# A change to a kernel

A Trainium2 kernel in raw Bass. Each change is traced through the code before it is run; then its result is given, and at the end why.

## The inputs

From the reference program:

~~~python
kernel_name = 'mk_prb_d1_jaxref_r8_b8db9f'
~~~

The reference program's inputs, by name, type and shape:

~~~text
L0_attn_x: float32 [4, 512, 256]
L0_attn_Wq: float32 [256, 256]
L0_attn_Wk: float32 [256, 16]
L0_attn_Wv: float32 [256, 16]
L0_attn_Wo: float32 [256, 256]
L0_attn_bo: float32 [256]
L0_ffn_router_w: float32 [256, 64]
L0_ffn_router_bias: float32 [64]
L0_ffn_wg: float32 [64, 256, 64]
L0_ffn_wu: float32 [64, 256, 64]
L0_ffn_wd: float32 [64, 64, 256]
L0_ffn_swg: float32 [2, 256, 256]
L0_ffn_swu: float32 [2, 256, 256]
L0_ffn_swd: float32 [2, 256, 256]
~~~

## The kernel

This version passes the check below. Parts that the changes do not touch are left out, as marked.

~~~python
import itertools
from contextlib import ExitStack
import numpy as np
import concourse.bass as bass
from concourse import mybir
B, L, D = 4, 512, 256
H, HD = 16, 16
ROT = HD // 4
WINDOW = 64
ROPE_BASE = 10000.0
MASKED = -1.0e9
E, F, TOPK = 64, 64, 4
S, HS = 2, 256
P = 128
NT = B * L // P
TPB = L // P
NC = D // P
QB = P // WINDOW
NBLK = NT * TOPK + E - 1
NQK = (H + 1) * HD
NPROJ = NQK + HD + E
# ... lines 22 to 26 left out
QROWS = 16
# ... lines 28 to 36 left out
def layout_constants():
# ... lines 38 to 63 left out
    for first in (True, False):
        e = np.zeros((2 * EDGE, NQG, P), np.float32)
        for u in range(NQG):
            lo = u % (WINDOW // QROWS) * QROWS
            e[:EDGE, u] = key[None, :] == lo + 1 + r[:, None]
            e[EDGE:, u] = key[None, :] == lo + 1 + WINDOW + r[:, None]
            none = (key <= lo) | (key >= lo + WINDOW + QROWS) | (first & (u < WINDOW // QROWS) & (key < WINDOW))
            e[:, u, none] = 0.0
            e[0, u, none] = e[EDGE, u, none] = 1.0
        edges.append(e.reshape(2 * EDGE, NQG * P))
    edge_rows = np.ascontiguousarray(np.concatenate([sees] + edges, 1))
    pack = lambda d: ({n: a.shape[1] for n, a in d.items()}, np.concatenate([np.asarray(a, np.float32) for a in d.values()], 1))
    w32, a32 = pack(f32)
    w16, a16 = pack(b16)
    to_b16 = lambda a: ((a.view(np.uint32) + 0x8000) >> 16).astype(np.uint16)
# ... lines 79 to 85 stand in the diff
    "stats moments var scaled rs normed biased route member totals_read rank_read slots rows "
    "q_left diag wslice shifted gate k_out k_near o_out max mpart max_out rden a_tok ah hs h y_out_dve expert_read with_x based sum "
    "v_fill fill prep roped k_split weights x_bo "
).split() + [f"fetched{T}" for T in range(NT - 1)] + [f"last_fetched{k}" for k in range(TOPK)]
# ... lines 90 to 105 left out
def build(nc, x, Wq, Wk, Wv, Wo, bo, router_w, router_bias, wg, wu, wd, swg, swu, swd, c32, c16, edges, w32, w16, out):
# ... lines 107 to 115 left out
    psum = ctx.enter_context(nc.psum_tensor("bank", [P, 8 * 512], f32))
    bank = [psum[:, i * 512:(i + 1) * 512] for i in range(8)]
# ... lines 118 to 120 left out
    wdn = sb("wdn", [P, E // 2 * D])
    xall = sb("xall", [P, NT * TOPK * D])
# ... lines 123 to 129 left out
    unread = sb("unread", [P, 1])
# ... lines 131 to 134 left out
    ident, identb = k32["ident"], k16["identb"]
# ... lines 136 to 146 left out
    diag, onesf = brow[:, 0:P], brow[:, P:2 * P]
    erow = sm.take(P)
    EG = 8
# ... lines 150 to 163 left out
    wproj = ar.take(NC * NPROJ).rearrange("p (c n) -> p c n", c=NC)
# ... lines 165 to 195 left out
    NX, NB, NY, NW = 8, 3, 6, 4
# ... lines 197 to 201 left out
    sg = [rg.take(P) for _ in range(NB)]
    yb = [rg.take(D) for _ in range(NY)]
    aTb = rg.take(NC * P).rearrange("p (c n) -> p c n", c=NC)
    ob = rg.take(D)
    XB = NT * TOPK
    x_half = [xall[:, c * P:] for c in range(NC)]
    wall_v = wall[:, :].rearrange("p (e n) -> p e n", n=WE)
    wdn_v = wdn[:, :].rearrange("p (j d) -> p j d", d=D)
    GN = GT * P
    af = Region(xall)
    wsh = af.take(NC * 2 * S * HS).rearrange("p (c g n f) -> p c g n f", c=NC, g=2, n=S)
    wshd = af.take(FC * D).rearrange("p (k d) -> p k d", k=FC)
    LATE_AT = af.o // D + E - 1
    acc = af.take(NT * D).rearrange("p (t d) -> p t d", t=NT)
    ACC_AT = af.o // D + E - 1
    hs = [af.take(FC * GN).rearrange("p (k n) -> p k n", k=FC) for _ in range(2)]
    th, ah = [af.take(GN) for _ in range(2)], [af.take(GN) for _ in range(2)]
    yk = wall[:, 0:NT * TOPK * D].rearrange("p (t k d) -> p t k d", t=NT, k=TOPK)
    out_t = out.rearrange("b (t p) d -> (b t) p d", p=P)
    small_bank = bank[6]
# ... lines 222 to 228 stand in the diff
        for g in range(NT // GT + 1):
            for k in range(FC):
                if g < NT // GT:
# ... lines 232 to 241 stand in the diff
    late_tile = lambda T, i: LATE_TILES[T][i] if T < len(LATE_TILES) else ()
    proj_bank = lambda T: bank[(5, 7, 4, 6)[T] if T < TPB else (5, 7)[T % 2] if T < 2 * TPB else 7]
    BUSY = 22
    on_dve = lambda i: i < XB and i % 3 == 2
    N_Y_ACT = sum(not on_dve(i) for i in range(NBLK))
    def y_copied(i):
# ... lines 248 to 254 stand in the diff
        def wide_free():
            if wide_reader:
                sem, n = wide_reader[-1]
                pe.wait_ge(sem, n)
        def small_free():
            if small_reader:
                sem, n = small_reader[-1]
                pe.wait_ge(sem, n)
        def transpose_x(T):
# ... lines 264 to 269 left out
            pe.transpose(bank[T % 2][:, 0:P], x_n[b][:, t, 0::NC], ident)
            pe.transpose(bank[T % 2][:, P:2 * P], x_n[b][:, t, 1::NC], ident).then_inc(s["x_T"], 1)
# ... lines 272 to 284 left out
        def project(T):
            if T == 0:
                pe.wait_ge(s["wproj"], LOADS["wproj"])
# ... lines 288 to 295 left out
            ins.then_inc(s["proj"], 1)
        def stack(T, i):
# ... lines 298 to 300 left out
            if i == 0:
                pe.wait_ge(s["q_part"], 3 * T + 3)
            if T == 0 and i == 0:
                pe.wait_ge(s["proj_qk"], TPB)
            if T or i:
                pe.wait_ge(s["q_out"], 2 * T + i)
# ... lines 307 to 309 left out
            ins.then_inc(s["q_T"], 1)
        def stack_k(T):
            pe.wait_ge(s["k_split"], T // TPB + 1)
            small_free()
            pe.transpose(small16[0:SROWS + MROWS, 0:P], ktok[:, T, :], identb).then_inc(s["k_T"], 1)
            small_reader.append((s["k_out"], T + 1))
        def maxima(T, w):
            if w == 0:
                pe.wait_ge(s["k_near"], T + 1)
                pe.wait_ge(s["q_out"], 2 * T + 2)
            if T == 0 and w == 0:
                pe.wait_ge(s["edges"], 3 * 16)
            for e in range(2):
                n = PER_T * T + 2 * w + e
                if n >= 2:
                    pe.wait_ge(s["max"], n - 1)
                for i in range(4):
                    u, g = 4 * w + 2 * e + i // 2, i % 2
                    at = u % 4 * QROWS + 1
                    ins = pe.matmul(bank[e][:, i * NEAR:(i + 1) * NEAR],
                                    qS[0:KROWS, T % NQ, u, 8 * g:8 * g + 8, :].rearrange("p h q -> p (h q)"),
                                    kN[0:KROWS, near_of(T), u, at:at + NEAR], start=True, stop=True)
                ins.then_inc(s["by_query"], 1)
        def place(T):
            pe.wait_ge(s["mpart"], 2 * T + 2)
            small_free()
            pe.transpose(small16[0:MROWS * H, 0:P], negmax[T % 2].rearrange("p m n -> p (m n)"),
                         identb).then_inc(s["max_T"], 1)
            small_reader.append((s["max_out"], T + 1))
        def scores(T, w, e):
            n = PER_T * T + 2 * w + e
            if w == 0 and e == 0:
                pe.wait_ge(s[f"placed{T % 2}"], (T // 2 + 1) * MROWS * 16)
            if n == 0:
                pe.wait_ge(s["rank_read"], 2)
            if n >= 2:
                pe.wait_ge(s["exp"], n - 1)
            for i in range(2):
                u = 4 * w + 2 * e + i
                ins = pe.matmul(bank[2 + e][:, i * 256:(i + 1) * 256], kN[0:KROWS, near_of(T), u, :],
                                qS[0:KROWS, T % NQ, u, :, :].rearrange("p h q -> p (h q)"), start=True, stop=True)
            ins.then_inc(s["by_key"], 1)
        def weigh(T, w):
            n = QB * T + w
            pe.wait_ge(s["exp"], 2 * n + 2)
            if w == 1:
                v = v0[:, T, :]
            else:
                v = v1[:, T, :]
                if T % TPB == 0:
                    pe.wait_ge(s[f"v1_{T // TPB}"], 32)
                if T:
                    pe.wait_ge(s["o_out"], T)
                else:
                    pe.wait_ge(s["proj_qk"], 2 * TPB - 1)
            by_head = probs[n % 2].rearrange("p (u h q) -> p u h q", u=4, h=H)
            for j in range(4):
                ins = pe.matmul(bank[5][32 * j:32 * j + 32, w * 256:(w + 1) * 256], v,
                                by_head[:, :, 4 * j:4 * j + 4, :].rearrange("p u h q -> p u (h q)"), start=True, stop=True)
            ins.then_inc(s["weighted"], 1)
        def tokens(T):
            pe.wait_ge(s["o_out"], T + 1)
            small_free()
            for g in range(4):
                ins = pe.transpose(small_bank[:, g * P:(g + 1) * P], oT[:, g, :], ident)
            ins.then_inc(s["o_T"], 1)
            small_reader.append((s["a_tok"], T + 1))
        def attention(T):
            pe.wait_ge(s["a_tok"], T + 1)
            for c in range(NC):
                ins = pe.transpose(small_bank[:, c * P:(c + 1) * P], a_tok[:, c * P:(c + 1) * P], ident)
            ins.then_inc(s["a_T"], 1)
            small_reader.append((s["aT"], T + 1))
        def project_out(T):
            if T == 0:
                pe.wait_ge(s["wo"], LOADS["wo"])
            pe.wait_ge(s["aT"], T + 1)
            wide_free()
            for c in range(NC):
                ins = pe.matmul(bank[7][:, 0:D], aTb[:, c, :], wo_sb[:, c, :], start=c == 0, stop=c == NC - 1)
            ins.then_inc(s["attended"], 1)
            wide_reader.append((s["with_x"], T + 1))
        def totals():
            small_free()
            for i in range(2):
                pe.wait_ge(s["member"], i + 1)
                for t in range(8):
                    ins = pe.matmul(small_bank[:, i * E:(i + 1) * E], k16["ones"], member[:, 8 * i + t, :],
                                    start=t == 0, stop=t == 7)
            ins.then_inc(s["totals"], 1)
            small_reader.append((s["totals_read"], 1))
        def rank(i):
# ... lines 402 to 405 left out
            ranks = bank[2 + i][:, :].rearrange("p (t e) -> p t e", e=E)
            pe.matmul(ranks, k16["before"], here, start=True, stop=False, skip_group_check=True)
            for t in range(7):
                pe.matmul(ranks[:, t + 1:, :], k16["ones"], member[:, 8 * i + t, :].unsqueeze(1).to_broadcast([P, 7 - t, E]),
                          start=False, stop=False, skip_group_check=True)
# ... lines 411 to 419 stand in the diff
            for n, (kind, i) in enumerate(shared_units()):
                o = banks[n % len(banks)]
                if reader[n % len(banks)]:
                    sem, at = reader[n % len(banks)]
                    pe.wait_ge(sem, at)
                if kind == "hidden":
                    g, k = divmod(i, FC)
                    ex, f0 = divmod(k * P, HS)
                    if i == 0:
                        pe.wait_ge(s["wsh"], LOADS["wsh"])
                    for half in range(2):
                        for c in range(NC):
                            ins = pe.matmul(o[:, half * GN:(half + 1) * GN], wsh[:, c, half, ex, f0:f0 + P],
                                            xnT[:, c, g * GN:(g + 1) * GN], start=c == 0, stop=c == NC - 1)
                    ins.then_inc(s["shared"], 1)
                    reader[n % len(banks)] = (s["hs"], i + 1)
                else:
# ... lines 437 to 440 left out
                    for k in range(FC):
                        ins = pe.matmul(o[:, 0:D], hs[T // GT % 2][:, k, t * P:(t + 1) * P], wshd[:, k, :], start=k == 0,
# ... lines 443 to 445 left out
        def turn(b):
            pe.wait_ge(s[f"xrow{b % NX}"], (b // NX + 1) * 16)
            if b >= 2:
# ... lines 449 to 460 stand in the diff
                pe.wait_ge(s["wslice"], 1)
            if i % 4 == 0 and i < NBLK:
                pe.load(block_reg[i // 4 % 2], wslice[0:1, 2, i:i + 4])
# ... lines 464 to 470 stand in the diff
            o = pe.snap(block_reg[i // 4 % 2][i % 4], min_val=0, max_val=(XB - 1) * D)
            for c in range(NC):
                ins = pe.matmul(bank[1 + i % NB][:, 0:P], wcur[i % NW][:, c * 2 * F:(c + 1) * 2 * F],
                                x_half[c][:, bass.ds(o, P)], start=c == 0, stop=c == NC - 1)
            ins.then_inc(s["up"], 1)
        down_reg = [[ctx.enter_context(pe.register(f"down{n}_{i}")) for i in range(4)] for n in range(2)]
        def find_down(i):
            if i % 4 == 0 and i < NBLK:
                pe.load(down_reg[i // 4 % 2], wslice[0:1, 1, i:i + 4])
        def down(i):
            if i == 0:
# ... lines 482 to 487 stand in the diff
                pe.wait_ge(sem, n)
            o = pe.snap(down_reg[i // 4 % 2][i % 4], min_val=0, max_val=(E // 2 - 1) * D)
            pe.matmul(y_bank(i), hT[i % NB], wdn[:, bass.ds(o, D)], start=True, stop=True).then_inc(s["down"], 1)
        busy()
        for T in range(NT):
# ... lines 493 to 499 left out
            if T == 13:
                stack_k(0)
            if T == 14:
# ... lines 503 to 512 stand in the diff
                stack(T + 1, 0)
            for t in late_tile(T, 1):
# ... lines 515 to 538 stand in the diff
            if T == EXPERT_ROW:
                expert_row()
            if T + 2 < NT:
# ... lines 542 to 567 stand in the diff
        act.dma_start(wproj[:, :, NQK + HD:], rows(router_w)).then_inc(s["router"], 16)
        def root(n):
            ts = slice(NORM[n][0] * TPB, (NORM[n][-1] + 1) * TPB)
            act.wait_ge(s["var"], n + 1)
            act.activation(newt[:, ts], var[:, ts], ACT.Sqrt).then_inc(s["root"], 1)
        def copy_xT(T):
            act.wait_ge(s["x_T"], T + 1)
            act.activation(xnT[:, :, T * P:(T + 1) * P], bank[T % 2][:, 0:D].rearrange("p (c n) -> p c n", c=NC),
                           ACT.Copy).then_inc(s["xT_out"], 1)
        def copy_qk(T):
            act.wait_ge(s["proj"], T + 1)
            act.activation(qkv[:, T, 0:NQK + HD], proj_bank(T)[:, 0:NQK + HD], ACT.Copy, scale=0.5).then_inc(s["proj_qk"], 1)
        def copy_logits(i):
            act.wait_ge(s["biased"], i + 1)
            act.activation(logit[:, 8 * i:8 * i + 8, :], bank[2 + i][:, :].rearrange("p (t e) -> p t e", e=E),
                           ACT.Copy).then_inc(s["logit"], 1)
        def cast(T, part):
            q, qt = qk[:, T, 0:H, :], qtok[T % 2]
            n, first = QPARTS.count(part), QPARTS.index(part)
            if part == 0:
                if T >= 2:
                    act.wait_ge(s["q_T"], 2 * (T - 2) + 2)
                act.wait_ge(s["roped"], T + 1)
            else:
                act.wait_ge(s["q_left"], 2 * T + part)
            source = q if part == 0 else rest[part - 1]
            act.activation(qt[:, :, first:first + n, :], source.unsqueeze(2).to_broadcast([P, H, n, HD]),
                           ACT.Copy).then_inc(s["q_part"], 1)
        def stack(T, i):
            act.wait_ge(s["q_T"], 2 * T + i + 1)
            if T >= NQ and i == 0:
                act.wait_ge(s["by_key"], XT(T - NQ))
            o = bank[4][:, :].bitcast(bf16).rearrange("p (h n) -> p h n", n=P)
            act.activation(qS[0:SROWS + MROWS, T % NQ, :, 8 * i:8 * i + 8, :].rearrange("p u h q -> p h u q"),
                           o[0:SROWS + MROWS].rearrange("p h (u q) -> p h u q", u=NQG), ACT.Copy).then_inc(s["q_out"], 1)
        def scores(T, w, e):
            n = QB * T + w
            if n >= 2 and e == 0:
                act.wait_ge(s["weighted"], n - 1)
            act.wait_ge(s["by_key"], 2 * n + e + 1)
            act.activation(probs[n % 2][:, e * 512:(e + 1) * 512], bank[2 + e][:, :], ACT.Exp).then_inc(s["exp"], 1)
        def attention(T):
            act.wait_ge(s["a_T"], T + 1)
            if T:
                act.wait_ge(s["attended"], T)
            act.activation(aTb, small_bank[:, 0:D].rearrange("p (c n) -> p c n", c=NC), ACT.Copy).then_inc(s["aT"], 1)
# ... lines 614 to 616 left out
        def shared():
            banks = [bank[i] for i in (0, 4, 7, 1, 2)]
            for n, (kind, i) in enumerate(shared_units()):
                if kind == "hidden":
                    act.wait_ge(s["shared"], i + 1)
                    if i >= 2:
# ... lines 623 to 642 stand in the diff
                act.wait_ge(s["h"], i - NB + 1)
            act.activation(sg[i % NB][0:F], bank[1 + i % NB][0:F, 0:P], ACT.Silu).then_inc(s["silu"], 1)
        def copy_y(i):
            if on_dve(i):
                return
            act.wait_ge(s["down"], i + 1)
            if i >= NY:
                act.wait_ge(s[f"y{i % NY}"], i // NY * 16)
            act.activation(yb[i % NY], y_bank(i), ACT.Copy).then_inc(s["y_out"], 1)
        act.wait_ge(s["v_fill"], 3)
        act.activation(unread[:, :], v1[:, 0, 0:1], ACT.Sqrt)
        root(0)
        for T in range(NT):
# ... lines 656 to 673 left out
                cast(1, 1)
            if T == 15:
                stack(0, 1)
# ... lines 677 to 684 stand in the diff
                cast(T + 2, 0)
            if T + 1 < NT:
                stack(T + 1, 0)
            for t in late_tile(T, 1):
                copy_qk(t)
            if T + 2 < NT:
# ... lines 691 to 701 stand in the diff
            for t in late_tile(T, 3):
                copy_qk(t)
            if T + 1 < NT:
# ... lines 705 to 726 stand in the diff
        shared()
    def vector(dve):
        rs_n = [0]
# ... lines 730 to 758 left out
        def stack(T):
            dve.wait_ge(s["k_T"], T + 1)
# ... lines 761 to 767 left out
        def near(T):
            there = [t for t in range(T) if near_of(t) == near_of(T)]
            if there:
                dve.wait_ge(s["by_key"], XT(there[-1]))
# ... lines 772 to 774 left out
            dve.tensor_copy(in_steps(to, (n * P, QB), (P + QROWS, n), (1, NEAR + 1)),
                            in_steps(of, (WINDOW, QB), (QROWS, n), (1, NEAR + 1))).then_inc(s["k_near"], 1)
        def leave(T, part):
            q, qt = qk[:, T, 0:H, :], qtok[T % 2]
            dve.wait_ge(s["q_part"], 3 * T + part + 1)
            if part:
                dve.wait_ge(s["q_left"], 2 * T + 1)
            dve.tensor_tensor(rest[part], q if part == 0 else rest[0], qt[:, :, QPARTS.index(part), :],
                              ALU.subtract).then_inc(s["q_left"], 1)
        def maxima(T, w):
            for e in range(2):
                dve.wait_ge(s["by_query"], PER_T * T + 2 * w + e + 1)
                dve.tensor_reduce(maxf[T % 2][:, w * 8 + 4 * e:w * 8 + 4 * e + 4],
                                  bank[e][:, 0:4 * NEAR].rearrange("p (g n) -> p g n", g=4), AX.X, ALU.max,
                                  negate=True).then_inc(s["max"], 1)
        def split(T):
            m, f = negmax[T % 2], maxf[T % 2]
            dve.wait_ge(s["max"], XT(T))
            if T >= 2:
                dve.wait_ge(s["max_T"], T - 1)
            dve.tensor_copy(m[:, 0, :], f).then_inc(s["mpart"], 1)
            dve.wait_ge(s["mpart"], 2 * T + 1)
            dve.tensor_tensor(m[:, 1, :], f, m[:, 0, :], ALU.subtract).then_inc(s["mpart"], 1)
        def place(T):
            dve.wait_ge(s["max_T"], T + 1)
            if T >= 2:
                dve.wait_ge(s[f"placed{T % 2}"], T // 2 * MROWS * 16)
            dve.tensor_copy(negmaxT[T % 2][0:MROWS * H, :], small16[0:MROWS * H, 0:P]).then_inc(s["max_out"], 1)
        def output(T):
            dve.wait_ge(s["weighted"], QB * T + 2)
            if T:
                dve.wait_ge(s["o_T"], T)
            dve.tensor_copy(oT.rearrange("p g (a q) -> p a g q", q=QROWS),
                            bank[5][:, :].rearrange("p (a g q) -> p a g q", g=4, q=QROWS)).then_inc(s["o_out"], 1)
        def tokens(T):
            o = small_bank[:, :].rearrange("p (j c) -> p j c", c=2 * HD)
            dve.wait_ge(s["o_T"], T + 1)
            if T:
                dve.wait_ge(s["a_T"], T)
            dve.reciprocal(rden.unsqueeze(2), o[:, :, HD:HD + 1]).then_inc(s["rden"], 1)
            dve.wait_ge(s["rden"], T + 1)
            dve.tensor_tensor(a_tok.rearrange("p (j c) -> p j c", c=HD), o[:, :, 0:HD],
                              rden.unsqueeze(2).to_broadcast([P, H, HD]), ALU.mult).then_inc(s["a_tok"], 1)
        def add_x(T):
            b, t = divmod(T, TPB)
            dve.wait_ge(s["attended"], T + 1)
            dve.wait_ge(s["x_bo"], b + 1)
# ... lines 822 to 827 stand in the diff
            ins.then_inc(s["route"], 1)
            dve.wait_ge(s["route"], route_n[0])
        over_k = lambda v: v.unsqueeze(2).to_broadcast([P, NT, TOPK])
        def routing():
# ... lines 832 to 834 left out
            chain(dve.memset(biased[:, :, E:], BEYOND))
            for i in range(2):
                ts = slice(8 * i, 8 * i + 8)
                dve.wait_ge(s["logits"], ts.stop)
                dve.tensor_tensor(biased[:, ts, 0:E], bank[2 + i][:, :].rearrange("p (t e) -> p t e", e=E),
                                  bias_sb[:, :].unsqueeze(1).to_broadcast([P, 8, E]), ALU.add).then_inc(s["biased"], 1)
                dve.wait_ge(s["biased"], i + 1)
                for t in range(8 * i, 8 * i + 8):
                    ins = dve.max(top8[:, t, :], biased[:, t, 0:E])
# ... lines 844 to 853 left out
            dve.tensor_copy(starts, small_bank[:, 0:2 * E].rearrange("p (i e) -> p i e", i=2)).then_inc(s["totals_read"], 1)
# ... lines 855 to 862 left out
            for i in range(2):
                ts = slice(8 * i, 8 * i + 8)
                dve.wait_ge(s["ranked"], i + 1)
                dve.tensor_tensor(lifted[:, ts, :], bank[2 + i][:, :].rearrange("p (t e) -> p t e", e=E),
                                  starts[:, i, :].unsqueeze(1).to_broadcast([P, 8, E]), ALU.add).then_inc(s["rank_read"], 1)
# ... lines 868 to 878 left out
            dve.memset(onesf, 1.0).then_inc(s["diag"], 1)
# ... lines 880 to 920 left out
            chain(dve.tensor_reduce(emax, gate[:, :, :], AX.X, ALU.add))
            chain(dve.reciprocal(emax, emax))
            dve.tensor_tensor(gate[:, :, :], gate[:, :, :], over_k(emax), ALU.mult).then_inc(s["gate"], 1)
# ... lines 924 to 930 stand in the diff
            chain(dve.tensor_scalar(halfmask[:, :], diag, k32["half"], None, ALU.is_equal))
            chain(dve.scalar_tensor_tensor(onesf, diag, -float(E // 2), erow, ALU.mult, ALU.add))
            yield
            chain(dve.tensor_scalar(wslice[0:1, 1, :], onesf[0:1, :], float(D), None, ALU.mult))
            chain(dve.scalar_tensor_tensor(diag[0:1, :], erow[0:1, :], -1.0, k16["ramp"][0:1, :], ALU.mult, ALU.add))
            chain(dve.tensor_scalar(diag[0:1, :], diag[0:1, :], float(NT * TOPK - 1), None, ALU.min))
            dve.tensor_scalar(wslice[0:1, 2, :], diag[0:1, :], float(D), None, ALU.mult).then_inc(s["wslice"], 1)
        def hidden(i):
            u = bank[1 + i % NB][F:P, 0:P]
            dve.wait_ge(s["silu"], i + 1)
            if i >= NB:
                dve.wait_ge(s["down"], i - NB + 1)
            for half in (slice(0, F), slice(F, P)):
                ins = dve.scalar_tensor_tensor(hT[i % NB][half], u, halfmask[half, i:i + 1], sg[i % NB][0:F],
                                               ALU.mult, ALU.mult)
            ins.then_inc(s["h"], 1)
        def copy_y(i):
            if not on_dve(i):
                return
            dve.wait_ge(s["down"], i + 1)
            if i >= NY:
                dve.wait_ge(s[f"y{i % NY}"], i // NY * 16)
            dve.tensor_copy(yb[i % NY], y_bank(i)).then_inc(s["y_out_dve"], 1)
        def shared():
            banks = [bank[i] for i in (0, 4, 7, 1, 2)]
            for n, (kind, i) in enumerate(shared_units()):
# ... lines 957 to 968 left out
                else:
# ... lines 970 to 973 left out
                    dve.tensor_tensor(acc[:, T, :], acc[:, T, :], o[:, 0:D], ALU.add).then_inc(s["based"], 1)
# ... lines 975 to 1005 left out
        route = routing()
        next(route)
        leave(1, 0)
        next(route)
        stack(0)
# ... lines 1011 to 1053 stand in the diff
        pool.memset(v0[:, :, HD:], 0.5).then_inc(s["v_fill"], 1)
        pool.memset(v1[:, :, :], 0.5).then_inc(s["v_fill"], 1)
        pool.wait_ge(s["v_fill"], 2)
        pool.memset(v1[0:WINDOW, :, 0:HD], 0.0).then_inc(s["v_fill"], 1)
# ... lines 1058 to 1115 left out
        def pick_weights(i):
# ... lines 1117 to 1119 left out
            if i < E and i % EG == 0:
                pool.wait_ge(s[f"w{i // EG}"], LOADS["w"])
            if i >= NW:
                pool.wait_ge(s["up"], i - NW + 1)
# ... lines 1124 to 1128 left out
        for T in range(TPB):
# ... lines 1130 to 1134 left out
        for b in range(B):
            pool.wait_ge(s["normed"], (b + 1) * TPB)
            pool.tensor_tensor(x_in[b], x_in[b], bo_sb.unsqueeze(1).to_broadcast([P, TPB, D]), ALU.add).then_inc(s["x_bo"], 1)
        slots = scatter()
        for T in range(NT):
# ... lines 1140 to 1145 left out
            else:
                for i in range(SCATTERED_AT(T)):
                    if i < 2:
                        pool.wait_ge(s["by_query"], PER_T * T + 2 * i + 2)
                    elif i == 2:
                        pool.wait_ge(s["by_key"], PER_T * (T - 1) + 3)
                    else:
                        pool.wait_ge(s["weighted"], QB * (T - 1) + i - 2)
                    next(slots, None)
                    next(pieces, None)
        for _ in slots:
# ... lines 1157 to 1159 left out
        pool.wait_ge(s["weights"], NBLK)
        for i in range(NBLK - NY, NBLK):
            pool.wait_ge(s[f"y{i % NY}"], (i // NY + 1) * 16)
        pool.wait_ge(s["up"], NBLK)
        pool.wait_ge(s["rows"], 1)
        for T in range(NT):
# ... lines 1166 to 1169 left out
    def sync(sp):
        def load_x(b):
            sp.dma_start(x_in[b], x_b[b]).then_inc(s[f"x{b}"], 16)
        def load_experts(groups):
            for i in groups:
                es = slice(i * EG, (i + 1) * EG)
                for g, w in enumerate((wg, wu)):
                    src = w[es].rearrange("e (p c) f -> p c e f", c=NC)
                    for c in range(NC):
                        n = (2 * c + g) * F
                        sp.dma_start(wall_v[:, es, n:n + F], src[:, c]).then_inc(s[f"w{i}"], 16)
# ... lines 1181 to 1184 left out
        for w, n in ((Wq, H * HD), (Wk, HD), (Wv, HD)):
            sp.dma_start(wproj[:, :, col:col + n], rows(w)).then_inc(s["wproj"], 16)
# ... lines 1187 to 1189 left out
        sp.dma_start(cb[:, :].bitcast(mybir.dt.uint16), c16).then_inc(s["c16"], 16)
        sp.dma_start(bias_sb[:, :], router_bias.partition_broadcast(P)).then_inc(s["bias"], 16)
        sp.dma_start(bo_sb, bo.partition_broadcast(P)).then_inc(s["bo"], 16)
# ... lines 1193 to 1196 left out
        sp.dma_start(b16_bits(qS[edge].rearrange("p a u h q -> p a (u h q)")), every(sees, NQ)).then_inc(s["edges"], 16)
        sp.dma_start(b16_bits(kN[edge, 0].rearrange("p u n -> p (u n)")), first).then_inc(s["edges"], 16)
        sp.dma_start(b16_bits(kN[edge, 1:].rearrange("p a u n -> p a (u n)")), every(others, 2)).then_inc(s["edges"], 16)
        sp.wait_ge(s["x3"], 16)
        heads = Wo.rearrange("(j g e) d -> g j e d", g=4, e=HD)
        for g in range(4):
            r = g % 2 * 4 * HD
            sp.dma_start(wo_sb[r:r + 4 * HD, g // 2, :], heads[g]).then_inc(s["wo"], 16)
        for _ in load_experts(range(2)):
            pass
        sp.wait_ge(s["v_fill"], 3)
        def load_v1(b):
            ts = slice(b * TPB, (b + 1) * TPB)
            sp.wait_ge(s["proj_qk"], (b + 1) * TPB)
            sp.dma_start(v1[WINDOW:P, ts, 0:HD], v0[0:WINDOW, ts, 0:HD]).then_inc(s[f"v1_{b}"], 16)
            sp.dma_start(v1[0:WINDOW, b * TPB + 1:(b + 1) * TPB, 0:HD],
                         v0[WINDOW:P, b * TPB:(b + 1) * TPB - 1, 0:HD]).then_inc(s[f"v1_{b}"], 16)
        def load_down():
# ... lines 1215 to 1221 stand in the diff
            if T >= NQ:
                sp.wait_ge(s["by_key"], XT(T - NQ))
            for i in range(MROWS):
                dst = qS[SROWS + i:SROWS + i + 1, T % NQ, :, :, :].rearrange("o u (g h) q -> o (u g) (h q)", g=2)
                sp.dma_start(dst, negmaxT[T % 2][i * H:(i + 1) * H, :]).then_inc(s[f"placed{T % 2}"], 16)
        def store_base(T):
            sp.wait_ge(s["with_x"], T + 1)
            sp.dma_start(base_d[T], ob).then_inc(s["base_stored"], 16)
        def load_block(b):
            if b == 0:
                sp.wait_ge(s["scattered"], NT * TOPK * 16)
                sp.wait_ge(s["gate"], 1)
            if b == NX // 2:
                sp.wait_ge(s["wslice"], 1)
# ... lines 1236 to 1266 stand in the diff
            sp.dma_start(y_d[i * P:(i + 1) * P, :], yb[i % NY]).then_inc(s[f"y{i % NY}"], 16)
        def load_late():
            sp.wait_ge(s["up"], LATE_AT)
            for g, w in enumerate((swg, swu)):
                for n in range(S):
                    sp.dma_start(wsh[:, :, g, n, :], rows(w[n])).then_inc(s["wsh"], 16)
                    yield
            sp.dma_start(wshd, swd.rearrange("s (k p) d -> p (s k) d", p=P)).then_inc(s["wshd"], 16)
            yield
        def load_base():
            sp.wait_ge(s["up"], ACC_AT)
            for b in range(B):
                ts = slice(b * TPB, (b + 1) * TPB)
                sp.dma_start(acc[:, ts, :], base_d[ts].rearrange("t p d -> p t d")).then_inc(s[f"acc{b}"], 16)
                yield
# ... lines 1282 to 1291 stand in the diff
                next(late, None)
            if i > ACC_AT + 2 and i % 4 == 0:
                next(base, None)
        for i in range(NBLK - 4, NBLK):
            store_y(i)
        for _ in late:
            pass
        for T in range(NT):
            sp.wait_ge(s["sum"], TOPK * (T + 1))
            sp.dma_start(out_t[T], acc[:, T, :]).then_inc(s["out"], 16)
        sp.wait_ge(s["out"], NT * 16)
# ... lines 1303 to 1308 left out
_INS = ["x", "Wq", "Wk", "Wv", "Wo", "bo", "router_w", "router_bias", "wg", "wu", "wd", "swg", "swu", "swd"]
# ... lines 1310 to 1322 left out
~~~

## The check

Each version is built for the chip and then run in the instruction-level simulator with its race detector on. The run must end, and the outputs must be finite and agree with the reference within bounds. A version can fail by a data race, a semaphore race, a deadlock, NaN or inf, wrong values, a read of memory that it has not written, or a refusal by the build. The simulator fills memory that was never written with NaN and refuses most reads of bytes that still belong to an earlier tile.

## Change 1, to the kernel above

~~~diff
--- before.py
+++ after.py
@@ -79,7 +79,7 @@
     return (w32, a32), (w16, to_b16(a16)), to_b16(edge_rows)
 SEMAPHORES = (
     "x0 x1 x2 x3 edges c32 router wproj c16 bias scattered wsh wshd wo v1_0 v1_1 v1_2 v1_3 placed0 placed1 bo base_stored "
-    "w0 w1 w2 w3 w4 w5 w6 w7 wdn acc0 acc1 acc2 acc3 xrow0 xrow1 xrow2 xrow3 xrow4 xrow5 xrow6 xrow7 y0 y1 y2 y3 y4 y5 out "
+    "w0 w1 w2 w3 w4 w5 w6 w7 wdn wdn_end acc0 acc1 acc2 acc3 xrow0 xrow1 xrow2 xrow3 xrow4 xrow5 xrow6 xrow7 y0 y1 y2 y3 y4 y5 out "
     "x_T logits proj q_T k_T by_query max_T by_key weighted o_T a_T shared projected g_T up down "
     "totals ranked expert_row attended "
     "root xT_out logit proj_qk expo q_part q_out exp aT th gT_out silu y_out "
@@ -222,7 +222,7 @@
     small16 = small_bank[:, :].bitcast(bf16)
     rows = lambda w: w.rearrange("(p c) n -> p c n", c=NC)
     PER_T = QB * 2
-    LOADS = {"wproj": 3 * 16, "wsh": 2 * S * 16, "wo": 4 * 16, "w": 2 * NC * 16, "wdn": E // EG * 16}
+    LOADS = {"wproj": 3 * 16, "wsh": 2 * S * 16, "wo": 4 * 16, "w": 2 * NC * 16, "wdn": 6 * 16, "wdn_end": 2 * 16}
     XT = lambda T: (T + 1) * PER_T
     last_fill = 1 + 2 + 2
     def shared_units():
@@ -232,10 +232,10 @@
                     yield "hidden", g * FC + k
                 if g and k % 2:
                     yield "project", (g - 1) * GT + k // 2
-    FIRST = 8
+    FIRST, OF_DVE, EARLY = 28, 12, 3
     ROUTE = ((1, 1, 1), (1, 0, 1))
-    route_at = lambda T: ROUTE[T] if T < len(ROUTE) else (0, 0, 2 - T % 2)
-    EXPERT_ROW, EXPONENTS = 12, 4
+    route_at = lambda T: ROUTE[T] if T < len(ROUTE) else (0, 0, 2 - T % 2 if T < 12 else 1)
+    EXPERT_ROW, EXPONENTS = 13, 4
     SCATTERED_AT = lambda T: 5 if T <= 11 else 4
     NORM = ((0,), (1,), (2, 3))
     LATE_TILES = (((4,), (5,), (6,), (7,)), ((8,), (), (9,), ())) + tuple(((), (), (t,), ()) for t in range(10, NT))
@@ -248,7 +248,7 @@
         done = sum(on_dve(j) == on_dve(i) for j in range(i + 1))
         return (s["y_out_dve"] if on_dve(i) else s["y_out"]), done
     y_bank = lambda i: bank[5 + i % 2][:, 0:D]
-    turn_bank = lambda b: bank[b % 2 if b < FIRST else 7 * (b % 2)]
+    turn_bank = lambda b: bank[4 * (b % 2)]
     def tensor(pe):
         small_reader = [(s["proj_qk"], TPB)]
         wide_reader = []
@@ -411,9 +411,9 @@
             pe.matmul(ranks, k16["lift"], here, start=False, stop=True, skip_group_check=True).then_inc(s["ranked"], 1)
         def expert_row():
             pe.wait_ge(s["diag"], 1)
-            small_free()
-            pe.matmul(small_bank[:, 0:P], onesf, diag, start=True, stop=True).then_inc(s["expert_row"], 1)
-            small_reader.append((s["expert_read"], 1))
+            wide_free()
+            pe.matmul(bank[7][:, 0:P], onesf, diag, start=True, stop=True).then_inc(s["expert_row"], 1)
+            wide_reader.append((s["expert_read"], 1))
         def shared():
             banks = [bank[i] for i in (0, 4, 7, 1, 2)]
             reader = [None] * len(banks)
@@ -449,12 +449,15 @@
                 pe.wait_ge(s["gT_out"], b - 1)
             elif b == 0:
                 pe.wait_ge(s["max"], XT(NT - 1))
-            if b == FIRST:
-                pe.wait_ge(s["with_x"], NT)
+            else:
+                pe.wait_ge(s["q_out"], 2 * NT)
             o = turn_bank(b)
             for c in range(NC):
                 ins = pe.transpose(o[:, c * P:(c + 1) * P], xrow[b % NX][:, c::NC], ident)
             ins.then_inc(s["g_T"], 1)
+        def turns(lo, hi):
+            for b in range(lo, hi):
+                turn(b)
         block_reg = [[ctx.enter_context(pe.register(f"block{n}_{i}")) for i in range(4)] for n in range(2)]
         def find_block(i):
             if i == 0:
@@ -464,7 +467,7 @@
         def up(i):
             if i == 0:
                 pe.wait_ge(s["exp"], XT(NT - 1))
-            pe.wait_ge(s["gT_out"], max(FIRST, min(i, XB - 1) + 1))
+            pe.wait_ge(s["gT_out"], min(i, XB - 1) + 1)
             if i >= NB:
                 pe.wait_ge(s["h"], i - NB + 1)
             pe.wait_ge(s["weights"], i + 1)
@@ -482,6 +485,8 @@
                 pe.wait_ge(s["attended"], NT)
                 pe.wait_ge(s["o_out"], NT)
                 pe.wait_ge(s["wdn"], LOADS["wdn"])
+            elif i == E // 2 - EG:
+                pe.wait_ge(s["wdn_end"], LOADS["wdn_end"])
             pe.wait_ge(s["h"], i + 1)
             if i >= 2:
                 sem, n = y_copied(i - 2)
@@ -503,10 +508,8 @@
                 stack(0, 1)
         logits(NT - 1)
         stack_k(1)
-        for T in range(NT + 2):
-            last = 0 < T <= NT
-            if T < NT:
-                maxima(T, 0)
+        for T in range(NT):
+            maxima(T, 0)
             for t in late_tile(T, 0):
                 project(t)
             if T + 1 < NT:
@@ -515,24 +518,22 @@
                 project(t)
             if T > 1:
                 tokens(T - 2)
-            if T < NT:
-                maxima(T, 1)
+            maxima(T, 1)
             for t in late_tile(T, 2):
                 project(t)
             if T == 0:
                 totals()
                 for i in range(2):
                     rank(i)
-            if last:
+            if T:
                 scores(T - 1, 0, 0)
                 scores(T - 1, 0, 1)
             if T > 1:
                 attention(T - 2)
-            if last:
+            if T:
                 scores(T - 1, 1, 0)
-            if T < NT:
-                place(T)
-            if last:
+            place(T)
+            if T:
                 scores(T - 1, 1, 1)
             for t in late_tile(T, 3):
                 project(t)
@@ -542,26 +543,45 @@
                 stack_k(T + 2)
             if T + 1 < NT:
                 stack(T + 1, 1)
-            if last:
+            if T:
                 weigh(T - 1, 0)
                 weigh(T - 1, 1)
             if T > 1:
                 project_out(T - 2)
-            if T >= NT:
-                for b in range(4 * (T - NT), 4 * (T - NT) + 4):
-                    turn(b)
+        turns(0, 4)
+        tokens(NT - 2)
+        turns(4, 8)
+        attention(NT - 2)
+        scores(NT - 1, 0, 0)
+        scores(NT - 1, 0, 1)
+        turns(8, 10)
+        scores(NT - 1, 1, 0)
+        scores(NT - 1, 1, 1)
+        turns(10, 12)
+        weigh(NT - 1, 0)
+        weigh(NT - 1, 1)
+        project_out(NT - 2)
+        turns(12, 16)
+        tokens(NT - 1)
         find_block(0)
-        for i in range(NBLK + 4):
+        for i in range(EARLY):
+            up(i)
+        turns(16, 20)
+        attention(NT - 1)
+        turns(20, 24)
+        project_out(NT - 1)
+        turns(24, FIRST)
+        find_down(0)
+        find_block(EARLY + 1)
+        for i in range(EARLY + 1, NBLK + 4):
             if FIRST <= i < XB:
                 turn(i)
-            if i >= 4:
-                down(i - 4)
-            if i >= 3:
-                find_down(i - 3)
-            if 1 <= i <= NBLK:
+            down(i - 4)
+            find_down(i - 3)
+            if i <= NBLK:
                 up(i - 1)
             find_block(i + 1)
-        pe.wait_ge(s["q_out"], 2 * NT)
+        pe.wait_ge(s["with_x"], NT)
         shared()
     def scalar(act):
         act.dma_start(cf[:, :], c32).then_inc(s["c32"], 16)
@@ -623,20 +643,22 @@
                         act.wait_ge(s["ah"], i - 1)
                     act.activation(th[i % 2], banks[n % len(banks)][:, 0:GN], ACT.Tanh, scale=0.5).then_inc(s["th"], 1)
         def turn(b):
-            if b == 0:
+            if b == OF_DVE:
+                act.wait_ge(s["gT_out"], OF_DVE)
                 act.wait_ge(s["q_left"], 2 * NT)
-                act.wait_ge(s["q_part"], 3 * NT)
                 act.wait_ge(s["k_T"], NT)
-                act.wait_ge(s["weighted"], QB * FIRST)
-            elif b == FIRST:
+                act.wait_ge(s["q_T"], 2 * NT)
+                act.wait_ge(s["proj"], NT)
                 act.wait_ge(s["weighted"], QB * NT)
             elif b == SCORES_AT:
                 act.wait_ge(s["by_key"], XT(NT - 1))
-                act.wait_ge(s["weighted"], QB * NT)
                 act.wait_ge(s["a_T"], NT)
                 act.wait_ge(s["attended"], NT)
             act.wait_ge(s["g_T"], b + 1)
             act.activation(xall[:, b * D:(b + 1) * D], turn_bank(b)[:, 0:D], ACT.Copy).then_inc(s["gT_out"], 1)
+        def turns(lo, hi):
+            for b in range(lo, hi):
+                turn(b)
         def silu(i):
             act.wait_ge(s["up"], i + 1)
             if i >= NB:
@@ -677,8 +699,7 @@
         copy_logits(0)
         cast(1, 2)
         copy_logits(1)
-        for T in range(NT + 2):
-            last = 0 < T <= NT
+        for T in range(NT):
             for t in late_tile(T, 0):
                 copy_qk(t)
             if T + 2 < NT:
@@ -691,11 +712,11 @@
                 cast(T + 2, 1)
             for t in late_tile(T, 2):
                 copy_qk(t)
-            if last:
+            if T:
                 scores(T - 1, 0, 0)
             if T > 1:
                 attention(T - 2)
-            if last:
+            if T:
                 scores(T - 1, 0, 1)
                 scores(T - 1, 1, 0)
                 scores(T - 1, 1, 1)
@@ -705,22 +726,27 @@
                 stack(T + 1, 1)
             if T + 2 < NT:
                 cast(T + 2, 2)
-            if T >= NT:
-                for b in range(4 * (T - NT), 4 * (T - NT) + 4):
-                    turn(b)
             if T == 0:
                 act.wait_ge(s["c32"], 16)
                 act.activation(unread[:, :], ident[:, 0:1], ACT.Exp)
             if T == EXPONENTS:
                 exponents()
-            if T == NT:
-                act.activation(unread[:, :], ident[:, 0:1], ACT.Silu)
-        for i in range(NBLK + 4):
+        attention(NT - 2)
+        for w in range(QB):
+            for e in range(2):
+                scores(NT - 1, w, e)
+        act.activation(unread[:, :], ident[:, 0:1], ACT.Silu)
+        turns(OF_DVE, 16)
+        for i in range(EARLY):
+            silu(i)
+        turns(16, 20)
+        attention(NT - 1)
+        turns(20, FIRST)
+        for i in range(EARLY + 1, NBLK + 4):
             if FIRST <= i < XB:
                 turn(i)
-            if i >= 4:
-                copy_y(i - 4)
-            if 1 <= i <= NBLK:
+            copy_y(i - 4)
+            if i <= NBLK:
                 silu(i - 1)
             if i == NBLK:
                 act.activation(unread[:, :], ident[:, 0:1], ACT.Tanh)
@@ -822,6 +848,17 @@
             if T:
                 dve.wait_ge(s["base_stored"], T * 16)
             dve.tensor_tensor(ob, bank[7][:, 0:D], x_in[b][:, t, :], ALU.add).then_inc(s["with_x"], 1)
+        def turn(b):
+            if b == 0:
+                dve.wait_ge(s["q_part"], 3 * NT)
+                dve.wait_ge(s["q_left"], 2 * NT)
+                dve.wait_ge(s["k_T"], NT)
+                dve.wait_ge(s["weighted"], QB * (NT - 2))
+            dve.wait_ge(s["g_T"], b + 1)
+            dve.tensor_copy(xall[:, b * D:(b + 1) * D], turn_bank(b)[:, 0:D]).then_inc(s["gT_out"], 1)
+        def turns(lo, hi):
+            for b in range(lo, hi):
+                turn(b)
         route_n = [0]
         def chain(ins):
             route_n[0] += 1
@@ -924,7 +961,7 @@
             yield
             dve.wait_ge(s["expert_row"], 1)
             dve.wait_ge(s["diag"], 1)
-            dve.tensor_copy(erow, small_bank[:, 0:P]).then_inc(s["expert_read"], 1)
+            dve.tensor_copy(erow, bank[7][:, 0:P]).then_inc(s["expert_read"], 1)
             dve.wait_ge(s["expert_read"], 1)
             chain(dve.tensor_scalar(wslice[0:1, 0, :], erow[0:1, :], float(WE), None, ALU.mult))
             chain(dve.tensor_scalar(diag, erow, float(E // 2), None, ALU.is_ge))
@@ -1011,43 +1048,44 @@
         near(0)
         next(route)
         leave(1, 1)
-        for T in range(NT + 2):
+        for T in range(NT):
             steps = route_at(T)
-            last = 0 < T <= NT
             if T + 1 < NT:
                 stack(T + 1)
-            if T < NT:
-                maxima(T, 0)
+            maxima(T, 0)
             if T + 2 < NT:
                 leave(T + 2, 0)
             if T > 1:
                 tokens(T - 2)
             for _ in range(steps[0]):
                 next(route, None)
-            if T < NT:
-                maxima(T, 1)
-                split(T)
+            maxima(T, 1)
+            split(T)
             for _ in range(steps[1]):
                 next(route, None)
             if T + 2 < NT:
                 leave(T + 2, 1)
-            if T < NT:
-                place(T)
+            place(T)
             for _ in range(steps[2]):
                 next(route, None)
             if T + 1 < NT:
                 near(T + 1)
-            if last:
+            if T:
                 output(T - 1)
             if T > 1:
                 add_x(T - 2)
-        for _ in route:
-            pass
-        for i in range(NBLK):
-            if i >= 4:
-                copy_y(i - 4)
-            if i >= 1:
-                hidden(i - 1)
+        turns(0, 4)
+        tokens(NT - 2)
+        turns(4, OF_DVE)
+        output(NT - 1)
+        add_x(NT - 2)
+        tokens(NT - 1)
+        for i in range(EARLY):
+            hidden(i)
+        add_x(NT - 1)
+        for i in range(EARLY + 1, NBLK):
+            copy_y(i - 4)
+            hidden(i - 1)
         hidden(NBLK - 1)
         shared()
     def gpsimd(pool):
@@ -1215,7 +1253,11 @@
             for j in range(0, E // 2, EG):
                 for h in range(2):
                     e = h * E // 2 + j
-                    sp.dma_start(wdn_v[h * F:(h + 1) * F, j:j + EG], wd[e:e + EG].rearrange("j f d -> f j d")).then_inc(s["wdn"], 16)
+                    end = j == E // 2 - EG
+                    if end and h == 0:
+                        sp.wait_ge(s["by_key"], XT(NT - 1))
+                    sp.dma_start(wdn_v[h * F:(h + 1) * F, j:j + EG],
+                                 wd[e:e + EG].rearrange("j f d -> f j d")).then_inc(s["wdn_end" if end else "wdn"], 16)
                     yield
         def place(T):
             sp.wait_ge(s["max_out"], T + 1)
@@ -1236,31 +1278,34 @@
             if b >= NX:
                 sp.wait_ge(s["g_T"], b - NX + 1)
             sp.dma_start(xrow[b % NX], xs_d[b * P:(b + 1) * P, :]).then_inc(s[f"xrow{b % NX}"], 16)
+        def load_blocks(lo, hi):
+            for b in range(lo, hi):
+                load_block(b)
         sp.wait_ge(s["normed"], NT)
         load_v1(0)
         loads = load_experts(range(2, EG - 2))
         last_but_one = load_experts((EG - 2,))
         DOWN_AT = 13
-        for T in range(NT + 2):
-            if T < NT:
-                place(T)
+        for T in range(NT):
+            if T == NT - 1:
+                load_blocks(0, NX)
+            place(T)
             if T % TPB == 2 and T + 2 < NT:
                 load_v1(T // TPB + 1)
             if T == 2 * TPB + 2:
                 loads = itertools.chain(loads, last_but_one)
             if T == DOWN_AT:
                 sp.wait_ge(s["gate"], 1)
-                loads = itertools.chain(loads, load_down())
-            if T == NT:
-                sp.wait_ge(s["by_key"], XT(NT - 1))
-            if T <= NT:
-                next(loads, None)
+                loads = load_down()
+            for _ in range(2 if T < DOWN_AT else 3 if T < NT - 1 else 0):
                 next(loads, None)
             if T > 1:
                 store_base(T - 2)
-            if T == NT - 1:
-                for b in range(NX):
-                    load_block(b)
+        load_blocks(NX, 20)
+        store_base(NT - 2)
+        load_blocks(20, 32)
+        store_base(NT - 1)
+        load_blocks(32, FIRST + NX)
         def store_y(i):
             sem, n = y_copied(i)
             sp.wait_ge(sem, n)
@@ -1282,10 +1327,12 @@
         late, base = load_late(), load_base()
         last_group = load_experts((EG - 1,))
         for i in range(NBLK):
-            if i + NX < XB:
+            if FIRST <= i < XB - NX:
                 load_block(i + NX)
             if i % 4 == 0:
                 next(last_group, None)
+            if i in (2, 6):
+                next(loads, None)
             if i >= 4:
                 store_y(i - 4)
             if i > LATE_AT + 2 and i % 2:
~~~

### Trace

1. The diff in order.
   - `SEMAPHORES` and `LOADS` add `wdn_end` (32) and cut `wdn` to 96.
   - `FIRST` goes 8 to 28, with new `OF_DVE` 12 and `EARLY` 3. `route_at` gives one step for T>=12, and `EXPERT_ROW` becomes 13.
   - `turn_bank` becomes banks 0 and 4. `expert_row` moves from bank 6 to bank 7, and the `erow` copy follows.
   - PE `turn`, `up` and `down` waits change, and the PE tail is unrolled.
   - Scalar takes turns 12 and up, with new waits and an unrolled tail. Vector gains `turn` for blocks 0..11, and the drain of `route` goes.
   - `load_down` splits its semaphore. SP loads blocks 0..7 before `place(15)`, then in groups, and two `wdn` loads move into the block loop.

2. `wdn` counts. `range(0, 32, 8)` times two halves gives 8 DMAs: six on `wdn` (96) and two, at j=24, on `wdn_end` (32). SP takes 3 at T=13, 3 at T=14, 0 at T=15, then `if i in (2, 6)` one each, so all 8 issue. The seventh resume meets `sp.wait_ge(s["by_key"], XT(NT - 1))` first. Could `down(i)` with i<24 read slots 24..31? `diag = ramp - erow` gives the x block of step i as i minus its expert, so the expert is at most i, and below 24 the slot is below 24. `down(24)` waits for `wdn_end`, which SP issues at i=6 after `store_y(2)`. No cycle.

3. `loads = load_down()` drops whatever remains of the expert loads. The passing code took two per T for T<13 and then exactly 2*4=8 for `load_down` in T=13..16, so the earlier generators had to be spent by then for the last `wdn` loads to issue. The rate below 13 is unchanged, so nothing is dropped.

4. Does `last_group` at i=0 lose the old `by_key` wait at T==NT? SP has by then waited in `load_blocks(32, 36)` for `g_T` 28. PE issues `scores(NT - 1, ...)` before turns 10..11, and the Trainium skill states on its TensorE page that matmuls complete in program order. So `g_T` 28 implies those reads are over.

5. `gT_out` has two incrementers. Vector does 0..11 and Scalar 12..63; `act.wait_ge(s["gT_out"], OF_DVE)` puts every Scalar increment after the twelfth Vector one. Counts remain unambiguous.

6. Banks 0 and 4. Turn 0 waits `max` 64 (bank 0 last read by `maxima(15)`), turn 1 waits `q_out` 32 (bank 4 last read by Scalar `stack`), and b>=2 waits `gT_out` b-1, the reader two back. Early `up` uses banks 1, 2 and 3: bank 1's reader is covered by the `max` wait of turn 0, and banks 2 and 3 by `exp` 64. `shared` takes 0 and 4 after `up(126)` waited `gT_out` 64, and bank 7 after the new `with_x` 16. The `q_out` wait removed there is now met at turn 1.

7. Bank 7 for the expert row. At T=13 no late tile projects (indices end at T=7). `wide_free` waits for `with_x` 11, issued by Vector at T=12. `project_out(11)` then waits `expert_read`, and Vector reaches `add_x(11)` at T=13, so the copy must lie at or before T=13's step, but after T=12 (at T=12 Vector would block before PE's `place(13)`). Loop steps: 3+2+15=20 through T=11, then 21 at T=12, 22 at T=13, 23 and 24 after. In the passing code, steps 21 and 22 both lay in T=12 with the row also at T=12. There the read had to be in T=12, because `stack_k(14)` next needed the small bank while T=11 would have been too early. So the read is step 21 or 22. Step 22 fits; step 21 would stall. The yields that decide it are left out.

8. Is `route` finished without the drain? After the read there is one printed `yield`, then `wslice`: step 23 for a read at 22, at T=14. One spare step follows, so `wslice` is signalled before SP asks at T=15.

9. SP at T=15: `load_blocks(0, NX)` waits for `scattered`, `gate` and `wslice` before `place(15)`. The printed Pool waits for T=15 go to `by_query` 64, `by_key` 59 and `weighted` 29. Those are `maxima(15)`, `scores(14)` and `weigh(14)`, none needing `place(15)`. No cycle in printed lines.

10. Tail walk. PE turns 0..3 need Vector turns; Vector `turn(0)` needs `weighted` 28, done at T=15. Tokens(14) follows turns 0..3 on both engines. Vector turns 4..11 need turns, Scalar's `attention(14)` and `scores(15)`, SP's `place(15)`, and blocks 8..11 of SP `load_blocks(8, 20)` with `g_T` up to 4. `weigh(15)` then frees `output(15)`. `add_x(14)` needs `attended` 15 and `base_stored` 14*16, done. SP stores base 14 after `g_T` 12, then loads up to block 31 on `g_T` 24, which PE issues before `project_out(15)`. Vector `hidden(0..2)` precede `add_x(15)`, and Scalar `silu(0..2)` precede turns 16..19 and `attention(15)`, matching PE. Loads 32..35 need `g_T` 28. At i=28 SP loads 36 on `g_T` 29, PE's first act at i=28. The chain closes.

11. Scalar's `SCORES_AT` branch waits `attended` 16, while PE runs turns 16..23 before `project_out(15)`. Turn 23 needs `gT_out` 22, so a value below 22 would hang. Its definition is left out. It is likely above 22; this is an estimate.

12. Overwriting `xall` earlier. Vector blocks 0..11 wait `q_part`, `q_left`, `k_T` and `weighted` 28. The passing code asked 16 for eight blocks, so the values there seem laid out by tile; twelve blocks at that rate need about 24, and 28 exceeds it. PE reads of `qtok` precede `g_T` 1 in PE order. Blocks from 12 wait `weighted` 32, `q_T`, `proj`. The layout itself is left out.

13. Registers: `find_block(0)`, ups 0..2, `find_down(0)`, `find_block(4)`, then i=4 runs `down(0)`, `up(3)`, `find_block(5)`. The same sequence as formerly, except that `find_down(0)` stood before `up(2)`, with the four-entry sets alternating.

14. The riskiest access is Vector's early write of `xall` blocks 0..11, closed by `dve.wait_ge(s["weighted"], QB * (NT - 2))` and its neighbours. The next is the expert row, whose step count has one fitting value. Nothing printed breaks; a hang through step 7 or 11 is the residual. A pass is forecast.

Verdict before the run: it passes the check (chance of passing: 77 in 100).

### Result

The version passed the check. It also gave the right result on a Trainium2 chip.

## Why change 1 passed

A near version deadlocked:

~~~text
DeadlockException: Deadlock detected!
simulate(): machine quiescent with 6 timeline(s) still parked — deadlock:
  Core 0: PE waits for SP, SP waits for ACT, ACT waits for PE.
  Core 0: PE is stuck at I-2379 (EventSemaphore, just before kernel.py:493): s_wdn (Sem130) is 112 and must be >= 128. SP I-283 (DMACopy, kernel.py:1254) would add 16, but comes 2 instructions after I-280, where SP is stuck.
  Core 0: SP is stuck at I-280 (DMACopy, kernel.py:1306): s_y_out (Sem182) is 0 and must be >= 1. ACT I-6607 (Activation, kernel.py:671) would add 1, but ACT is stuck at it; 105 more instructions would add to it.
[cut]
~~~

From that version to this one:

~~~diff
--- before.py
+++ after.py
@@ -80,5 +80,5 @@
 SEMAPHORES = (
     "x0 x1 x2 x3 edges c32 router wproj c16 bias scattered wsh wshd wo v1_0 v1_1 v1_2 v1_3 placed0 placed1 bo base_stored "
-    "w0 w1 w2 w3 w4 w5 w6 w7 wdn acc0 acc1 acc2 acc3 xrow0 xrow1 xrow2 xrow3 xrow4 xrow5 xrow6 xrow7 y0 y1 y2 y3 y4 y5 out "
+    "w0 w1 w2 w3 w4 w5 w6 w7 wdn wdn_end acc0 acc1 acc2 acc3 xrow0 xrow1 xrow2 xrow3 xrow4 xrow5 xrow6 xrow7 y0 y1 y2 y3 y4 y5 out "
     "x_T logits proj q_T k_T by_query max_T by_key weighted o_T a_T shared projected g_T up down "
     "totals ranked expert_row attended "
@@ -223,5 +223,5 @@
     rows = lambda w: w.rearrange("(p c) n -> p c n", c=NC)
     PER_T = QB * 2
-    LOADS = {"wproj": 3 * 16, "wsh": 2 * S * 16, "wo": 4 * 16, "w": 2 * NC * 16, "wdn": E // EG * 16}
+    LOADS = {"wproj": 3 * 16, "wsh": 2 * S * 16, "wo": 4 * 16, "w": 2 * NC * 16, "wdn": 6 * 16, "wdn_end": 2 * 16}
     XT = lambda T: (T + 1) * PER_T
     last_fill = 1 + 2 + 2
@@ -486,4 +486,6 @@
                 pe.wait_ge(s["o_out"], NT)
                 pe.wait_ge(s["wdn"], LOADS["wdn"])
+            elif i == E // 2 - EG:
+                pe.wait_ge(s["wdn_end"], LOADS["wdn_end"])
             pe.wait_ge(s["h"], i + 1)
             if i >= 2:
@@ -1252,5 +1254,9 @@
                 for h in range(2):
                     e = h * E // 2 + j
-                    sp.dma_start(wdn_v[h * F:(h + 1) * F, j:j + EG], wd[e:e + EG].rearrange("j f d -> f j d")).then_inc(s["wdn"], 16)
+                    end = j == E // 2 - EG
+                    if end and h == 0:
+                        sp.wait_ge(s["by_key"], XT(NT - 1))
+                    sp.dma_start(wdn_v[h * F:(h + 1) * F, j:j + EG],
+                                 wd[e:e + EG].rearrange("j f d -> f j d")).then_inc(s["wdn_end" if end else "wdn"], 16)
                     yield
         def place(T):
~~~

The place most easily broken was the tail of the `wdn` loads. SP now issues the last two of the eight `load_down` DMAs inside the block loop, by `if i in (2, 6)`, and `store_y(0)` at i=4 and `store_y(1)` at i=5 stand before the eighth. `store_y(0)` needs `copy_y(0)`, which needs `down(0)`.

In the near version all eight DMAs count on `wdn`, and `down(0)` waits for `E // EG * 16` = 128. The message shows the cycle: `s_wdn (Sem130) is 112 and must be >= 128`, so seven had landed; SP is stuck on `s_y_out`, "2 instructions" before the DMA that would add the last 16; ACT waits for PE. The stuck store is `store_y(0)`, whose wait is the one that asks `y_out` for 1.

In this version `down(0)` waits only for `"wdn": 6 * 16`, all issued at T=13 and T=14. The j=24 pair counts on `wdn_end`, first awaited at `elif i == E // 2 - EG`, `down(24)`. By then `y_out` has moved and SP has passed i=6. Reading slots 24..31 only from step 24 is safe because a step's expert number is at most the step's index. The deciding rule is from code and message: a wait must not need an increment queued behind an instruction that needs the waiter.

The trace in hindsight. Step 2 decided it: six loads on `wdn`, two on `wdn_end`, and no cycle. Its order at i=6 is false, though: `next(loads, None)` stands before `store_y(i - 4)`, so the eighth load comes before `store_y(2)` and is queued behind only `store_y(0)` and `store_y(1)`. The conclusion holds, since those two need only `down(0)` and `down(1)`, which no longer wait for the eighth load.

Step 3 holds. The old loop added `load_down` by `itertools.chain` and took two at T=13, 14, 15 and 16; since `down(0)` there needs 128, all eight had to issue in those takes, so the earlier generators were already empty.

Steps 7, 8 and 11 rested on left-out yields and on `SCORES_AT`, estimated; step 12 on the left-out layout. The pass settles the hang doubts of 7 and 11 for this build. Step 10 dates `weighted` 28 one iteration late: `weigh(13)` brings it at T=14, which does no harm to the argument.

To carry over. When DMA loads are moved later into a loop that also stores results, count how many are issued before the first store's wait, and, where that store needs the first consumer of the loads, check that the consumer's semaphore value asks for no more than those.
